# A change to a kernel

A Trainium2 kernel in raw Bass. Each change is traced through the code before it is run; then its result is given, and at the end why.

## The inputs

From the reference program:

~~~python
kernel_name = 'mk_seq_postln_d1_jaxref_r2_db3043'
_drawn_inputs = setup_inputs
def setup_inputs(seed: int=0):
    np.random.seed(seed)
    _w = jnp.asarray
    def _L0_attn_setup():
        import jax, jax.numpy as jnp
        import numpy as np
        import math
        D_MODEL = 512
        NHEAD = 16
        M = 128
        D_K = D_MODEL // NHEAD
        EPS = 1e-06
        def create_orf(key, d_k, m):
            k1, k2 = jax.random.split(key)
            n_blocks = math.ceil(m / d_k)
            blocks = jax.random.normal(k1, (n_blocks, d_k, d_k), dtype=jnp.float32)
            q, _ = jnp.linalg.qr(blocks)
            scale = jnp.linalg.norm(jax.random.normal(k2, (m, d_k), dtype=jnp.float32), axis=1)
            return scale[:, None] * q.reshape(-1, d_k)[:m]
        def feature_map(x, orf):
            m, d_k = orf.shape
            proj = x @ orf.T / d_k ** 0.25
            norm = jnp.sum(x * x, axis=-1, keepdims=True) / (2.0 * math.sqrt(d_k))
            return (jnp.exp(proj - norm) + EPS) / math.sqrt(m)
        key = jax.random.key(seed)
        ks = jax.random.split(key, 10)
        s = 1.0 / math.sqrt(D_MODEL)
        inp = {'x': jax.random.normal(ks[0], (4, 2048, D_MODEL), dtype=jnp.float32)}
        names = ['q', 'k', 'v', 'o']
        for i, n in enumerate(names):
            inp[f'W{n}'] = jax.random.uniform(ks[1 + 2 * i], (D_MODEL, D_MODEL), dtype=jnp.float32, minval=-s, maxval=s)
            inp[f'b{n}'] = jax.random.uniform(ks[2 + 2 * i], (D_MODEL,), dtype=jnp.float32, minval=-s, maxval=s)
        inp['orf'] = create_orf(ks[9], D_K, M)
        return inp
    _L0_attn_in = _L0_attn_setup()
    def _L0_ffn_setup():
        import jax, jax.numpy as jnp
        import numpy as np
        EPS = 1e-05
        @jax.custom_vjp
        def ste_quantize(w):
            scale = jnp.maximum(jnp.mean(jnp.abs(w)), EPS)
            return jnp.clip(jnp.round(w / scale), -1.0, 1.0)
        def _ste_fwd(w):
            return (ste_quantize(w), None)
        def _ste_bwd(_, g):
            return (g,)
        ste_quantize.defvjp(_ste_fwd, _ste_bwd)
        key = jax.random.key(seed)
        k1, k2 = jax.random.split(key)
        x = jax.random.normal(k1, (8, 4096, 512), dtype=jnp.float32)
        weight = jax.random.normal(k2, (512, 512), dtype=jnp.float32) * 0.02
        return {'x': x, 'weight': weight}
    _L0_ffn_in = _L0_ffn_setup()
    _d = {'L0_attn_x': _L0_attn_in['x'], 'L0_attn_Wq': _L0_attn_in['Wq'], 'L0_attn_bq': _L0_attn_in['bq'], 'L0_attn_Wk': _L0_attn_in['Wk'], 'L0_attn_bk': _L0_attn_in['bk'], 'L0_attn_Wv': _L0_attn_in['Wv'], 'L0_attn_bv': _L0_attn_in['bv'], 'L0_attn_Wo': _L0_attn_in['Wo'], 'L0_attn_bo': _L0_attn_in['bo'], 'L0_attn_orf': _L0_attn_in['orf'], 'L0_ffn_weight': _L0_ffn_in['weight']}
    _x0 = _d['L0_attn_x']
    _d['L0_attn_x'] = jax.random.normal(jax.random.fold_in(jax.random.key(seed), 1), (8, 1024, 512), dtype=_x0.dtype)
    del _x0
    return _d
def setup_inputs(seed=0):
    import zlib
    import numpy as np
    out = dict(_drawn_inputs(seed))
    spreads = {}
    factors = {}
    for name, (base, spread) in spreads.items():
        noise = np.random.default_rng([zlib.crc32(name.encode()), seed]).standard_normal(out[name].shape)
        drawn = base * np.exp(spread * noise) if base else spread * noise
        out[name] = jnp.asarray(drawn.astype(out[name].dtype))
    for name, factor in factors.items():
        out[name] = (out[name] * factor).astype(out[name].dtype)
    return out
~~~

## The kernel

This version passes the check below. Parts that the changes do not touch are left out, as marked.

~~~python
import math
from contextlib import ExitStack
import concourse.bass as bass
from concourse import mybir
F32, F32R = mybir.dt.float32, mybir.dt.float32r
ACT, ALU = mybir.ActivationFunctionType, mybir.AluOpType
B, L, D, H, DH, M = 8, 1024, 512, 16, 32, 128
P = 128
KT = D // P
TT = L // P
HG = 4
NG = H // HG
NU = 2 * NG
HALF = L // 2
EPS, LN_EPS, W_EPS = 1e-6, 1e-5, 1e-5
C_EXP = DH ** -0.25
A_SQ = math.sqrt(1.0 / (2.0 * math.sqrt(DH)) / C_EXP)
QK = 3 * DH + 1
WARM = 24
KK = 2 * DH + 2
def is_key(u):
    return u % 2 == 0
def unit_stages(b, u):
    g = u // 2
    def later(k):
        n = NU * b + u + k
        return (n // NU, n % NU) if n < NU * B else None
    def project(unit, h, part):
        return [("P", *unit, h, part)] if unit else []
    def take(kind, unit, h):
        return [(kind, *unit, h)] if unit else []
    def f(*tiles):
        return [("F", b, u, n) for n in tiles]
    def xt(*tiles):
        return [("XT", b + 1, t) for t in tiles] if b + 1 < B else []
    two, three = later(2), later(3)
    p = [project(two, 0, 1), project(two, 1, 0), project(two, 1, 1), project(three, 0, 0)]
    s0, s1, l0, l1, q0, q1 = (take(kind, two, h) for kind in "SLQ" for h in range(2))
    norm = [("N", *two)] if two else []
    lift = [("LIFT", *two), ("NL", *two)] if two else []
    if is_key(u):
        st = [[("ST", b - 1, t)] if u == 0 and b else [] for t in (TT - 2, TT - 1)]
        half = [("G", b, g, r) for r in range(4)]
        if u == 0:
            seq = f(0, 1) + p[1] + s0 + l0 + f(2, 3) + q0 + st[0] + p[2] + f(4, 5) + half + s1 + l1 + f(6, 7) + q1 + norm + lift
            seq += st[1] + p[3]
        else:
            seq = f(0, 1) + p[0] + f(2, 3) + p[1] + s0 + l0 + f(4, 5) + q0 + half + p[2] + f(6, 7) + s1 + l1 + q1 + norm + lift + p[3]
        if u == 0 and b == 0:
            seq += [("WA", 0, k) for k in range(KT)]
        if u == 2 and b == 0:
            seq += [("WF", 0, 1)]
        if u == 2 and 0 < b < B - 1:
            seq += [("LX", b + 1, t) for t in range(4)]
        return seq
    kv = [("G", b, g, r) for r in range(4, 8)]
    if u < NU - 1:
        seq = p[0] + f(0, 1)
        if u == 1 and b == 0:
            seq += [("WS", 0)]
        if b + 1 == B and u == NU - 3:
            seq += p[1] + s0 + l0 + kv + f(2, 3) + p[2] + f(4, 5) + s1 + q0 + [("KVT", b, g)] + f(6, 7) + l1 + [("GG", b, g, 0)] + q1 + norm + lift
            seq += [("GG", b, g, 1), ("R", b, g, 0)] + [("LR", b, t) for t in range(4)]
        elif u < NU - 3:
            seq += kv + f(2, 3) + p[1] + [("KVT", b, g)] + s0 + l0 + f(4, 5) + p[2] + f(6, 7) + s1 + q0 + [("GG", b, g, 0)]
            seq += l1 + p[3] + [("R", b, g, 0), ("GG", b, g, 1)] + q1 + norm + lift
        else:
            seq += xt(0) + kv + f(2, 3) + p[1] + [("KVT", b, g)] + s0 + l0 + xt(1, 2) + f(4, 5) + xt(3)
            seq += [("LX", b + 1, t) for t in range(4, TT) if b + 1 < B] + p[2] + [("GG", b, g, 0), ("R", b, g, 0)] + q0
            seq += s1 + xt(4) + f(6, 7) + xt(5) + l1 + p[3] + xt(6, 7) + [("GG", b, g, 1)] + q1 + norm + lift
            seq += [("LR", b, t) for t in range(4)]
        seq += [("R", b, g, 1)] if b + 1 < B or u < NU - 3 else []
        if u == 1 and b == 0:
            seq += [("WF", 0, 0)]
        if u == 3 and b == 0:
            seq.insert(seq.index(("L", 0, 5, 0)) + 1, ("WF", 0, 2))
            seq += [("WF", 0, 3)] + [("LX", 1, t) for t in range(4)]
        return seq
    if b + 1 == B:
        seq = [("AG", b, k, 0) for k in range(3)] + f(0, 1, 2) + kv + f(3) + [("KVT", b, g)] + f(4, 5) + [("A", b, 0), ("A", b, 1)]
        seq += [("OK", b, 0, k) for k in range(3)] + [("R", b, g - 1, 1), ("GG", b, g, 0), ("R", b, g, 0, 0), ("AG", b, g, 0, 0)] + f(6, 7)
        seq += [("OK", b, 1, k) for k in range(3)]
        seq += [("R", b, g, 0, 1), ("AG", b, g, 0, 1), ("OK", b, 0, 3), ("LN", b, 0), ("OK", b, 1, 3), ("LN", b, 1), ("A", b, 2), ("A", b, 3)]
        seq += [("GG", b, g, 1)] + [("OK", b, 2, k) for k in range(KT)] + [("LN", b, 2), ("Y", b, 0), ("A", b, 4)]
        return seq + [("LR", b, t) for t in range(4, TT)]
    v0 = [("V", b + 1, 0)] if two else []
    seq = p[0] + f(0, 1) + kv + f(2, 3) + p[1] + [("KVT", b, g)] + s0 + l0 + f(4, 5) + [("GG", b, g, 0)] + q0 + [("R", b, g, 0, 0)]
    seq += p[2] + f(6, 7) + s1 + l1 + [("A", b, 0), ("A", b, 1)] + v0 + [("R", b, g, 0, 1), ("GG", b, g, 1)]
    return seq + [("LR", b, t) for t in range(4, TT)]
def last_output_stages(b):
    def o(t, *chunks):
        return [("OK", b, t, k) for k in chunks or range(KT)]
    g = NG - 1
    seq = o(3) + [("AG", b, k, 1) for k in range(3)] + [("R", b, g, 1, 0), ("AG", b, g, 1, 0), ("YT", b, 0), ("LN", b, 3), ("Y", b, 1)]
    seq += [("A", b, 5)] + o(4, 0, 1, 2) + [("YT", b, 1), ("FF", b, 0), ("R", b, g, 1, 1), ("AG", b, g, 1, 1), ("Y", b, 2)]
    seq += [("A", b, 6), ("A", b, 7)]
    for t in range(4, TT):
        seq += o(t, 3) + [("LN", b, t)] + (o(t + 1, 0, 1, 2) if t + 1 < TT else []) + [("YT", b, t - 2), ("ST", b, t - 4), ("Y", b, t - 1), ("FF", b, t - 3)]
    seq += [("YT", b, TT - 2), ("ST", b, TT - 4), ("Y", b, TT - 1), ("FF", b, TT - 3), ("YT", b, TT - 1), ("FF", b, TT - 2)]
    return seq + [("ST", b, TT - 3), ("FF", b, TT - 1), ("ST", b, TT - 2), ("ST", b, TT - 1)]
def output_stages(b):
    more = b + 1 < B
    if not more:
        return last_output_stages(b)
    def v(t):
        return [("V", b + 1, t)]
    seq = [("O", b, 0), ("LN", b, 0), ("A", b, 2), ("R", b, NG - 1, 1, 0), ("O", b, 1), ("LN", b, 1), ("Y", b, 0), ("A", b, 3)]
    seq += [("O", b, 2), ("YT", b, 0), ("LN", b, 2), ("Y", b, 1)] + v(1) + [("FF", b, 0), ("YT", b, 1)]
    for t in range(3, TT):
        seq += ([("A", b, t + 1)] if t + 1 < TT else []) + [("O", b, t), ("LN", b, t), ("Y", b, t - 1), ("ST", b, t - 3)]
        seq += [("FF", b, t - 2)] + v(t - 1) + [("YT", b, t - 1)]
        if t == 3:
            seq += [("R", b, NG - 1, 1, 1)]
        if t == 4:
            seq += [("Q", b + 1, 1, 1), ("N", b + 1, 1)]
    seq += [("Y", b, TT - 1)] + v(TT - 1) + [("FF", b, TT - 2), ("ST", b, TT - 3), ("YT", b, TT - 1)]
    return seq + [("P", b + 1, 2, 0, 0), ("P", b + 1, 2, 0, 1), ("LIFT", b + 1, 1), ("FF", b, TT - 1), ("NL", b + 1, 1)]
def projected(u, h):
    return [("P", 0, u, h, 0), ("P", 0, u, h, 1), ("S", 0, u, h), ("L", 0, u, h), ("Q", 0, u, h)]
def first(kind, *tiles):
    return [(kind, 0, t) for t in tiles]
PROLOGUE = [("W", 0, 0, 0), ("W", 0, 0, 1)] + first("XT", 0) + [("W", 0, 0, 2), ("W", 0, 0, 3)] + first("LW", 1)
PROLOGUE += first("XT", 1, 2, 3) + first("V", 0) + first("W", 1) + first("LW", 2)
PROLOGUE += first("XT", 4) + first("V", 1) + first("XT", 5, 6, 7) + first("V", 2) + [("C", 0, 0), ("C", 0, 1)] + first("V", 3)
PROLOGUE += projected(0, 0)[:4] + [("W", 0, 2, 0), ("W", 0, 2, 1)] + projected(0, 1)[:4] + [("W", 0, 2, 2), ("W", 0, 2, 3)]
PROLOGUE += first("V", 4) + [("Q", 0, 0, 0), ("Q", 0, 0, 1), ("N", 0, 0), ("LIFT", 0, 0), ("NL", 0, 0)]
PROLOGUE += projected(1, 0) + first("V", 5) + projected(1, 1) + [("N", 0, 1), ("LIFT", 0, 1), ("NL", 0, 1)] + first("V", 6)
PROLOGUE += [("BO", 0)] + first("W", 3) + first("V", 7) + first("LW", 3) + [("P", 0, 2, 0, 0), ("P", 0, 2, 0, 1)]
SCHEDULE = list(PROLOGUE)
for _b in range(B):
    for _u in range(NU):
        SCHEDULE += unit_stages(_b, _u)
    SCHEDULE += output_stages(_b)
RING = {"V": (0, 1), "P": (0, 1), "O": (0, 1), "FF": (0, 1), "F": (2, 3, 4), "YT": (2, 3, 4)}
def ring(stage):
    if stage[0] == "OK":
        return (0, 1) if stage[2] < 2 else (0, 1, 2, 3, 4)
    if stage[0] in ("YT", "FF") and stage[1] + 1 == B:
        return (0, 1, 2, 3, 4)
    return RING.get(stage[0])
def bank_uses(seq):
    at = {stage: n for n, stage in enumerate(seq)}
    last = [(-1, None)] * 5
    held, out = {}, []
    for n, stage in enumerate(seq):
        if stage[0] in ("S", "L"):
            out.append((held[("P", *stage[1:], 0)], None))
        elif stage[0] == "LN":
            out.append((held.get(("O", *stage[1:]), held.get(("OK", *stage[1:], 0))), None))
        elif stage[0] == "P" and stage[4]:
            out.append((held[(*stage[:4], 0)], None))
        elif stage[0] == "OK" and stage[3]:
            out.append((held[(*stage[:3], 0)], None))
        elif ring(stage) is None:
            out.append((None, None))
        else:
            bank = min(ring(stage), key=lambda k: last[k][0])
# ... lines 158 to 162 left out
def attention_kernel(nc, x, xt, wq, wk, wv, wo, wff, bias, bo, orf, out):
    x_tiles = x.rearrange("b (t p) d -> b t p d", p=P)
    xt_tiles = xt.rearrange("b t p (k c) -> b t p k c", k=KT)
    out_tiles = out.rearrange("b (t p) d -> b t p d", p=P)
    ctx = ExitStack()
    with ctx:
        def sb(name, shape, dt=F32):
            return ctx.enter_context(nc.sbuf_tensor(name, shape, dt))
        def sem(name):
            return ctx.enter_context(nc.semaphore(name))
        WH = {w: sb(f"W{w}_hi", [P, KT, D], F32R) for w in "qkvo"}
        WL = {w: sb(f"W{w}_lo", [P, KT, D], F32R) for w in "qkvo"}
        WT3 = sb("W_ternary", [P, KT, D], F32R)
        XH, XL = sb("x_hi", [P, KT, L], F32R), sb("x_lo", [P, KT, L], F32R)
        VA = sb("values_then_attention", [P, TT, D])
        ST = sb("stacks", [P, 2, 4 * L], F32R)
        EH, EL = sb("unit_hi", [P, 2, L], F32R), sb("unit_lo", [P, 2, L], F32R)
        SQ = sb("squares", [P, L])
        FE = sb("features", [P, 8, HG, M + 1])
        XR = sb("rows", [P, 4, D])
        BO = sb("out_bias", [P, D])
        ident = sb("ident", [P, P])
        WQS = sb("orf_query", [P, HG, M], F32R)
        MA = sb("orf_key_a", [P, 2 * M], F32R)
        MB = sb("orf_key_b", [P, 2, 2 * M], F32R)
        ones = sb("ones", [P, P])
        KVS = sb("kv_ksum", [P, 2, 2 * P])
        KVT = sb("kv_ksum_t", [P, 2 * P])
        TQ, NT = sb("squares_turned", [P, HALF]), sb("norms_turned", [P, DH])
        NN = sb("norm_rows", [P, 2, 2, DH], F32R)
        DR = sb("den", [P, 2, HALF])
        DT = sb("dens_turned", [P, 16 * (DH + 2)])
        cols = sb("cols", [P, 128])
        def col(a, n=1):
            return cols[:, a:a + n]
        BC, ABC, BVC = col(0, NU), col(NU, NU), col(2 * NU, KT)
        EPSL, EXPO, EV = col(21), col(22), col(23)
        NSUM = col(96, DH)
        SC, HS, NHS = col(25), col(26), col(27)
        RSUM, CC, WSUM = col(28, 2 * NG), col(36, 2 * NG), col(44, KT)
        turned = DT[:, :].rearrange("p (a c) -> p a c", c=DH + 2)
        by_token = [col(64 + 16 * h, 16) for h in range(2)]
        stats = sb("stats", [P, 2, 4, 12])
        def ln(kind, t, a, n=1):
            return stats[:, kind, t % 4, a:a + n]
        PS = [ctx.enter_context(nc.psum_tensor(f"ps{i}", [P, 512], F32)) for i in range(8)]
        ND, DN = PS[5:7], PS[7]
        class Signal:
            def __init__(self, name, per, credit=0, step=1):
                self.sem, self.per, self.credit, self.step = sem(name), per, credit, step
            def nth(self, batch, k):
                return (self.credit + k + batch * self.per) * self.step
        t_v, t_p = Signal("v_done", TT), Signal("p_done", 2 * NU)
        t_kvt = Signal("kvt_done", NG, 1)
        t_f, t_g, t_gg = Signal("f_done", 8 * NU, 9), Signal("g_done", 8 * NG), Signal("gg_done", 2 * NG, 1)
        t_o, t_yt, t_ff = Signal("o_done", TT), Signal("yt_done", TT), Signal("ff_done", TT, 1)
        a_xhi, a_v, a_p = Signal("x_hi_ready", TT), Signal("v_ready", TT), Signal("unit_hi_sq_ready", 4 * NU)
        a_exp, a_kc = Signal("features_ready", 8 * NU), Signal("kv_copied", 3 * NG)
        a_c = Signal("eps_sums_ready", 2 * NG)
        a_ahi = Signal("a_hi_ready", TT)
        a_y, a_yhi, a_out = Signal("y_ready", TT), Signal("y_hi_ready", TT), Signal("out_ready", TT)
        v_xlo, v_plo, v_n = Signal("x_lo_ready", 4, 4), Signal("unit_lo_ready", 2 * NU), Signal("norms_ready", 3 * NU, 2)
        v_sq, v_ns = Signal("squares_read", 2 * NU, 2), Signal("squares_summed", 2 * NU, 2)
        v_ks = Signal("features_added", 7 * NG)
        v_kvc = Signal("kv_ready", NG)
        v_dt, v_dr = Signal("den_turned", 2 * NG, 1), Signal("den_steps", 2 * 2 * NG)
        v_rc, v_a = Signal("reciprocal_ready", 2 * NG, 0, 2), Signal("attention_ready", 2 * NG, 2, 2)
        v_alo, v_ylo = Signal("a_lo_ready", TT, TT), Signal("y_lo_ready", TT, 2)
        v_ln = [Signal("ln1_steps", 3 * TT, 1), Signal("ln2_steps", 3 * TT, 4)]
# ... lines 232 to 239 left out
        def x_split(b, t):
            if b == 0:
                return v_xlo.sem, t + 1
            return (v_xlo.sem, v_xlo.nth(b, t + 1)) if t < 4 else (g_xlo.sem, g_xlo.nth(b - 1, t - 3))
        KEY_LIFTS, QUERY_LIFTS = 10, 12
        lifted = [Signal("keys_lifted", NG * KEY_LIFTS, 1, 16), Signal("queries_lifted", NG * QUERY_LIFTS, 1, 16)]
        n_lifted = [Signal("norms_lifted_even", HG * NG, 0, 16), Signal("norms_lifted_odd", HG * NG, 0, 16)]
        def unit_lifted(eng, b, u):
            sig, count = lifted[u % 2], (KEY_LIFTS if is_key(u) else QUERY_LIFTS) * (u // 2 + 1)
            eng.wait_ge(sig.sem, sig.nth(b, count))
        def norms_lifted(eng, b, u):
            sig = n_lifted[u % 2]
            if b or u >= 0:
                eng.wait_ge(sig.sem, sig.nth(b, HG * (u // 2 + 1)))
        s_ld, s_k, s_act, s_pool = (sem(n) for n in ("setup_loaded", "setup_consts", "setup_w_hi", "setup_ones"))
        s_wlo, s_chain, s_cols, s_orf = (sem(n) for n in ("setup_w_lo", "setup_chain", "setup_columns", "setup_orf"))
        s_bvo, s_bo, s_abs, s_sum, s_scale, s_tern = (sem(n) for n in (
            "setup_bias_product", "setup_bias", "setup_w_abs", "setup_w_sum", "setup_w_scale", "setup_ternary"))
# ... lines 258 to 267 left out
        def x_stage(b, t):
            flat = XR[:, t % 4, :] if b else VA[:, t, :]
            return flat.rearrange("p (k c) -> p k c", k=KT)
        def normed(b, t):
            return XR[:, t % 4, :] if b + 1 < B else VA[:, t, :]
        last_hi, last_lo = (X[:, :, :].rearrange("p k (s d) -> p (k s) d", d=D) for X in (XH, XL))
        def group_tokens(g, at):
            t0, n = (4 * at[0], 4) if len(at) == 1 else (4 * at[0] + 2 * at[1], 2)
            return slice(t0, t0 + n), slice(P * g, P * (g + 1))
        def turned_rows(b, t):
            if b + 1 < B:
                return ST[:, 1, 2048:2560], ST[:, 1, 2560:3072]
            return last_hi[:, t, :], last_lo[:, t, :]
        def x_rows(t):
            return XR[:, t, :].rearrange("p (a m) -> p a m", a=HG) if t < 4 else FE[:, t - 4, :, 0:M]
# ... lines 283 to 295 left out
        BANKING = bank_uses(SCHEDULE)
        def steps():
            for stage, (bank, old) in zip(SCHEDULE, BANKING):
                ps = None if bank is None else PS[bank]
                yield stage[0], stage[1], stage[2:], ps, old
        block = ctx.enter_context(nc.Block())
        @block.sync
        def _(sp):
            def by_chunk(w):
                return w.rearrange("p (k o) -> p k o", k=KT)
            def load_x(b, t):
                sp.dma_start(x_stage(b, t), xt_tiles[b, t]).then_inc(d_xl[t].sem, 16)
# ... lines 308 to 319 left out
            def wait(semaphore, value):
                sp.wait_ge(semaphore, value)
                sp.sem_inc(s_pin, 1)
            def load_rows(b, t):
                sp.dma_start(x_rows(t), x_tiles[b, t].rearrange("p (a m) -> p a m", a=HG)).then_inc(d_xr[t].sem, 16)
            for kind, b, at, _, _ in steps():
                if kind == "LW":
                    n = at[0]
                    if n < 3:
                        wait(s_wlo, 4 * n)
                    else:
                        wait(s_wlo, 16)
                        wait(s_bvo, 1)
                    dst, src = ((raw["q"], wq), (raw["o"], wo), (raw_ff, wff))[n - 1]
# ... lines 334 to 343 left out
                elif kind == "LR":
                    t = at[0]
                    if t >= 4:
                        wait(t_gg.sem, t_gg.nth(b, 2 * NG))
                    elif b + 1 < B:
                        wait(*x_split(b + 1, t + 4))
# ... lines 350 to 386 left out
        def _(pool):
            filled = [1]
            def fill_where(t, base, pattern, cm, fill):
                pool.wait_ge(s_k, filled[0])
                filled[0] += 1
                nc.gpsimd.affine_select(out=t, in_=t, compare_op=ALU.not_equal, fill=fill, base=base,
                                        pattern=pattern, channel_multiplier=cm).then_inc(s_k, 1)
# ... lines 394 to 405 left out
            nc.gpsimd.memset(masks[3 * DH:QK], -1.0).then_inc(s_k, 1)
            pool.wait_ge(s_wlo, 12)
            nc.gpsimd.memset(FE[:, :, :, M:M + 1], 1.0).then_inc(s_pool, 1)
            def layer_scale(k, b, t):
                sig, n = g_ln[k], 3 * t
                pool.wait_ge(v_ln[k].sem, v_ln[k].nth(b, 3 * t + 3))
                nc.gpsimd.tensor_scalar(ln(k, t, 8), ln(k, t, 7), LN_EPS, None, ALU.add).then_inc(sig.sem, 1)
                pool.wait_ge(sig.sem, sig.nth(b, n + 1))
                nc.gpsimd.tensor_tensor(ln(k, t, 10), ln(k, t, 8), EXPO, ALU.pow).then_inc(sig.sem, 1)
                pool.wait_ge(sig.sem, sig.nth(b, n + 2))
                nc.gpsimd.tensor_scalar(ln(k, t, 11), ln(k, t, 6), ln(k, t, 10), -1.0, ALU.mult, ALU.mult).then_inc(sig.sem, 1)
            def wait(semaphore, value):
                pool.wait_ge(semaphore, value)
                pool.sem_inc(s_pin, 1)
            def lift_norms(b, u):
                slot = ST[:, u % 2, :].bitcast(F32)
                wait(t_f.sem, t_f.nth(b, 8 * (u - 1)))
                if u == 1:
                    wait(t_ff.sem, t_ff.nth(b, 0))
                wait(v_n.sem, v_n.nth(b, 3 * u + 3))
                for h in range(HG):
                    for part in range(1):
                        row, c = (2 * DH + 2 * part + h % 2, L * (2 + h // 2)) if is_key(u) else (3 * DH + part, L * h)
                        pool.dma_start(slot[row:row + 1, c:c + L].rearrange("o (t c) -> o t c", c=DH),
                                       NN[DH * h:DH * (h + 1), u % 2, part, :].bitcast(F32)).then_inc(n_lifted[u % 2].sem, 16)
            for kind, b, at, _, _ in steps():
                t = at[0] if at else 0
                if kind == "NL":
                    lift_norms(b, t)
                elif kind == "XT" and b and t >= 4:
                    c = slice(P * t, P * (t + 1))
                    pool.wait_ge(a_xhi.sem, a_xhi.nth(b, t + 1))
                    nc.gpsimd.tensor_tensor(XL[:, :, c], x_stage(b, t), XH[:, :, c].bitcast(F32),
                                            ALU.subtract).then_inc(g_xlo.sem, 1)
                elif kind == "A":
                    pool.wait_ge(d_xr[t].sem, d_xr[t].nth(b, 1))
                    if b + 1 == B and t < 2:
                        pool.wait_ge(v_kvc.sem, v_kvc.nth(b, NG))
                    elif b + 1 == B and t < 4:
                        pool.wait_ge(v_glo.sem, v_glo.nth(0, 5))
# ... lines 446 to 453 left out
        def _(act):
            for sig in d_st:
                act.sem_inc(sig.sem, sig.credit * sig.step)
            act.dma_start(BC, bias[:, 0:NU]).then_inc(s_ld, 16)
            act.dma_start(BVC, bias[:, NU:NU + KT]).then_inc(s_ld, 16)
            act.dma_start(orf_t, orf).then_inc(s_ld, 16)
            def split_hi(b, t):
                act.wait_ge(v_a.sem, v_a.nth(b, 6 + t // 4) + t % 4 // 2 + 1)
                if t < 2:
                    act.wait_ge(t_f.sem, t_f.nth(b, 8 * NU))
                else:
                    act.wait_ge(t_o.sem, t_o.nth(b, t - 1))
                nc.scalar.activation(ST[:, 1, D * (t % 2):D * (t % 2 + 1)], VA[:, t, :], ACT.Copy).then_inc(a_ahi.sem, 1)
            def apply_norm(k, b, t):
                act.wait_ge(g_ln[k].sem, g_ln[k].nth(b, 3 * t + 3))
                row = normed(b, t)
                nc.scalar.activation(row, row, ACT.Identity, scale=ln(k, t, 10), bias=ln(k, t, 11))\
                    .then_inc((a_y, a_out)[k].sem, 1)
            for kind, b, at, ps, _ in steps():
                u = at[0] if at else 0
                if kind == "W":
                    if u:
                        act.wait_ge(s_w[u - 1], 16)
                    for k in at[1:] or range(KT):
                        if u == 0:
                            act.wait_ge(s_wv[k], 16)
                        w = "vkqo"[u]
                        nc.scalar.activation(WH[w][:, k, :], raw[w][:, k, :], ACT.Copy).then_inc(s_act, 1)
                elif kind == "WA":
                    act.wait_ge(s_w[3], 16)
                    nc.scalar.activation(WT3[:, u, :], raw_ff[:, u, :], ACT.Abs, accum_out=WSUM[:, u:u + 1]).then_inc(s_abs, 1)
                elif kind == "XT":
                    act.wait_ge(d_xl[u].sem, d_xl[u].nth(b, 1))
                    if b:
                        act.wait_ge(t_p.sem, t_p.nth(b - 1, 2 * NU - 1 + u // 4))
                    nc.scalar.activation(XH[:, :, P * u:P * (u + 1)], x_stage(b, u), ACT.Copy).then_inc(a_xhi.sem, 1)
                elif kind == "V":
                    act.wait_ge(t_v.sem, t_v.nth(b, u + 1))
                    act.wait_ge(v_alo.sem, v_alo.nth(b, u + 1 - TT))
                    nc.scalar.activation(VA[:, u, :], ps[:, :], ACT.Copy).then_inc(a_v.sem, 1)
                elif kind == "S":
                    h, half = at[1], slice(HALF * at[1], HALF * (at[1] + 1))
                    if b == 0 and u == 0 and h == 0:
                        act.wait_ge(s_cols, 1)
                    act.wait_ge(t_p.sem, t_p.nth(b, 2 * u + h + 1))
                    if h == 0:
                        unit_lifted(act, b, u - 2)
                    nc.scalar.activation(EH[:, u % 2, half], ps[:, :], ACT.Identity, bias=BC[:, u:u + 1]).then_inc(a_p.sem, 1)
                    act.wait_ge(v_sq.sem, v_sq.nth(b, 2 * (u - 1) + h + 1))
                    nc.scalar.activation(SQ[:, half], ps[:, :], ACT.Square, bias=ABC[:, u:u + 1],
                                         scale=A_SQ).then_inc(a_p.sem, 1)
                elif kind == "F":
# ... lines 506 to 531 left out
                elif kind == "KVT":
                    act.wait_ge(a_kc.sem, a_kc.nth(b, 3 * u + 3))
                    act.wait_ge(v_dr.sem, v_dr.nth(b, 4 * u))
                    nc.scalar.activation(turned[:, :, DH], RSUM[:, 2 * u + 1:2 * u + 2].broadcast_to([P, 16]), ACT.Copy,
                                         scale=EPS).then_inc(a_c.sem, 1)
                    nc.scalar.activation(CC[:, 2 * u:2 * u + 1], RSUM[:, 2 * u:2 * u + 1], ACT.Copy, scale=EPS).then_inc(a_c.sem, 1)
                elif kind == "A" and b + 1 < B:
                    split_hi(b, u)
                elif kind == "AG":
                    tiles, c = group_tokens(u, at[1:])
                    if len(at) == 2:
                        act.wait_ge(v_a.sem, v_a.nth(b, 2 * u + at[1] + 1))
                        act.wait_ge(t_p.sem, t_p.nth(b, 2 * NU))
                    else:
                        act.wait_ge(v_a.sem, v_a.nth(b, 2 * u + at[1]) + at[2] + 1)
# ... lines 547 to 559 left out
        def _(dve):
# ... lines 561 to 563 left out
            def link(ins):
                chain[0] += 1
                ins.then_inc(s_chain, 1)
                dve.wait_ge(s_chain, chain[0])
            def constant_columns():
                dve.wait_ge(s_k, 5)
                dve.wait_ge(s_ld, 16 * 3)
                nc.vector.tensor_scalar(ABC, BC, A_SQ, None, ALU.mult)
                for k in range(KT):
                    last = nc.vector.tensor_scalar(bv_rep[:, P * k:P * (k + 1)], ones[:, :], BVC[:, k:k + 1], None, ALU.mult)
                last.then_inc(s_cols, 1)
# ... lines 575 to 593 left out
            def weight_scale():
                dve.wait_ge(s_sum, 1)
                link(nc.vector.reduce_sum(SC, ND[1][:, 0:KT], axis=mybir.AxisListType.X))
                link(nc.vector.tensor_scalar(SC, SC, 1.0 / (D * D), W_EPS, ALU.mult, ALU.max))
                link(nc.vector.tensor_scalar(HS, SC, 0.5, None, ALU.mult))
                nc.vector.tensor_scalar(NHS, SC, -0.5, None, ALU.mult).then_inc(s_scale, 1)
            def ternary(k):
                dve.wait_ge(s_scale, 1)
                link(nc.vector.tensor_scalar(WT3[:, k, :], raw_ff[:, k, :], NHS, None, ALU.is_lt))
                nc.vector.scalar_tensor_tensor(out=WT3[:, k, :], in0=raw_ff[:, k, :], scalar=HS, in1=WT3[:, k, :].bitcast(F32),
                                               op0=ALU.is_gt, op1=ALU.subtract).then_inc(s_tern, 1)
            def layer_stats(k, b, t, source):
                sig, row, n = v_ln[k], normed(b, t), 3 * t
                source().then_inc(sig.sem, 1)
                dve.wait_ge(sig.sem, sig.nth(b, n + 1))
                nc.vector.bn_stats(ln(k, t, 0, 6), row).then_inc(sig.sem, 1)
                dve.wait_ge(sig.sem, sig.nth(b, n + 2))
                dve.sem_inc(s_pin, 1)
                nc.vector.bn_aggr(ln(k, t, 6, 2), ln(k, t, 0, 6)).then_inc(sig.sem, 1)
            def add_features(b, g, r):
                if r == 0:
                    return
                dve.wait_ge(a_exp.sem, a_exp.nth(b, 16 * g + r + 1))
                total = DR[:, 0, :].rearrange("p (a m) -> p a m", a=HG)
                if r == 1:
                    dve.wait_ge(v_a.sem, v_a.nth(b, max(2 * g - 1, 0)))
                    ins = nc.vector.tensor_tensor(total, FE[:, 0, :, 0:M], FE[:, 1, :, 0:M], ALU.add)
                else:
                    dve.wait_ge(v_ks.sem, v_ks.nth(b, 7 * g + r - 1))
                    ins = nc.vector.tensor_tensor(total, total, FE[:, r, :, 0:M], ALU.add)
                ins.then_inc(v_ks.sem, 1)
            def split_lo(b, t):
                dve.wait_ge(a_ahi.sem, a_ahi.nth(b, t + 1))
                nc.vector.tensor_tensor(ST[:, 1, 1024 + D * (t % 2):1024 + D * (t % 2 + 1)], VA[:, t, :],
                                        ST[:, 1, D * (t % 2):D * (t % 2 + 1)].bitcast(F32), ALU.subtract).then_inc(v_alo.sem, 1)
            for kind, b, at, ps, _ in steps():
                u = at[0] if at else 0
                if kind == "W":
                    for k in at[1:] or range(KT):
                        w = "vkqo"[u]
                        dve.wait_ge(s_act, 4 * u + k + 1)
                        nc.vector.tensor_tensor(WL[w][:, k, :], raw[w][:, k, :], WH[w][:, k, :].bitcast(F32),
                                                ALU.subtract).then_inc(s_wlo, 1)
                elif kind == "C":
                    (constant_columns, constant_rows)[u]()
# ... lines 639 to 644 left out
                elif kind == "WF":
                    ternary(u)
                elif kind == "XT" and (b == 0 or u < 4):
                    dve.wait_ge(a_xhi.sem, a_xhi.nth(b, u + 1))
                    c = slice(P * u, P * (u + 1))
                    nc.vector.tensor_tensor(XL[:, :, c], x_stage(b, u), XH[:, :, c].bitcast(F32),
                                            ALU.subtract).then_inc(v_xlo.sem, 1)
                elif kind == "L":
                    h, half = at[1], slice(HALF * at[1], HALF * (at[1] + 1))
                    dve.wait_ge(a_p.sem, a_p.nth(b, 2 * (2 * u + h) + 2))
                    if h == 0:
                        unit_lifted(dve, b, u - 2)
                    nc.vector.scalar_tensor_tensor(out=EL[:, u % 2, half], in0=ps[:, :], scalar=BC[:, u:u + 1],
                                                   in1=EH[:, u % 2, half].bitcast(F32), op0=ALU.add,
                                                   op1=ALU.subtract).then_inc(v_plo.sem, 1)
                elif kind == "Q":
                    h, half = at[1], slice(HALF * at[1], HALF * (at[1] + 1))
                    n = 2 * u + h
                    dve.wait_ge(a_p.sem, a_p.nth(b, 2 * n + 2))
                    dve.wait_ge(v_ns.sem, v_ns.nth(b, n))
                    nc.vector.transpose(TQ[:, :], SQ[:, half]).then_inc(v_sq.sem, 1)
                    dve.wait_ge(v_sq.sem, v_sq.nth(b, n + 1))
                    if h == 0:
# ... lines 668 to 683 left out
                elif kind == "F" and is_key(u):
                    add_features(b, u // 2, at[1])
                elif kind == "GG":
                    g, h = u, at[1]
                    n, den = 2 * (2 * g + h), by_token[h]
                    dve.wait_ge(t_gg.sem, t_gg.nth(b, 2 * g + h + 1))
                    dve.wait_ge(v_a.sem, v_a.nth(b, 2 * g + h - 1))
                    nc.vector.transpose(turned[:, :, 0:DH], DN[:, :].rearrange("p (a c) -> p a c", c=DH)).then_inc(v_dt.sem, 1)
                    dve.wait_ge(v_dt.sem, v_dt.nth(b, 2 * g + h + 1))
                    dve.wait_ge(a_c.sem, a_c.nth(b, 2 * g + 2))
                    nc.vector.reduce_sum(den, turned[:, :, DH - 1:DH + 1], axis=mybir.AxisListType.X).then_inc(v_dr.sem, 1)
                    dve.wait_ge(v_dr.sem, v_dr.nth(b, n + 1))
                    nc.vector.reciprocal(den, den).then_inc(v_dr.sem, 1)
                elif kind == "R":
                    g, h = u, at[1]
                    dve.wait_ge(v_dr.sem, v_dr.nth(b, 2 * (2 * g + h) + 2))
                    parts = [at[2]] if len(at) > 2 else [0, 1]
                    t0, t1 = 2 * parts[0], 2 * parts[-1] + 2
                    den = DR[:, h, P * t0:P * t1]
                    n = HG * (t1 - t0)
                    of_tokens = by_token[h][:, HG * t0:HG * t1].unsqueeze(2).broadcast_to([P, n, DH])
                    nc.vector.transpose(den.rearrange("p (a c) -> p a c", c=DH), of_tokens).then_inc(v_rc.sem, len(parts))
                    dve.wait_ge(v_rc.sem, v_rc.nth(b, 2 * g + h) + parts[-1] + 1)
                    nc.vector.scalar_tensor_tensor(
                        out=VA[:, 4 * h + t0:4 * h + t1, P * g:P * (g + 1)],
                        in0=ND[h][:, P * t0:P * t1].rearrange("p (t c) -> p t c", c=P),
                        scalar=CC[:, 2 * g:2 * g + 1], in1=den.rearrange("p (t c) -> p t c", c=P),
                        op0=ALU.add, op1=ALU.mult).then_inc(v_a.sem, len(parts))
                elif kind == "A" and b + 1 < B:
                    split_lo(b, u)
                elif kind == "AG":
                    tiles, c = group_tokens(u, at[1:])
                    dve.wait_ge(a_ghi.sem, a_ghi.nth(0, groups.index(at) + 1))
                    nc.vector.tensor_tensor(last_lo[:, tiles, c], VA[:, tiles, c], last_hi[:, tiles, c].bitcast(F32),
                                            ALU.subtract).then_inc(v_glo.sem, 1)
                elif kind == "LN":
                    dve.wait_ge(t_o.sem, t_o.nth(b, u + 1))
                    dve.wait_ge(g_xb.sem, g_xb.nth(b, u + 1))
                    if u >= 4 and b + 1 < B:
                        dve.wait_ge(d_st[u % 4].sem, d_st[u % 4].nth(b, 1))
                    elif u >= 4:
                        dve.wait_ge(a_y.sem, a_y.nth(b, u - 3))
                    layer_stats(0, b, u, lambda: nc.vector.tensor_tensor(
                        normed(b, u).rearrange("p (a m) -> p a m", a=HG), ps[:, :].rearrange("p (a m) -> p a m", a=HG),
                        x_rows(u), ALU.add))
                elif kind == "YT":
                    dve.wait_ge(a_yhi.sem, a_yhi.nth(b, u + 1))
                    hi, lo = turned_rows(b, u)
                    nc.vector.tensor_tensor(lo, ps[:, :], hi.bitcast(F32), ALU.subtract).then_inc(v_ylo.sem, 1)
                elif kind == "FF":
                    dve.wait_ge(t_ff.sem, t_ff.nth(b, u + 1))
                    if u >= 4 and b + 1 == B:
                        dve.wait_ge(a_out.sem, a_out.nth(b, u - 3))
                    row = normed(b, u)
                    layer_stats(1, b, u, lambda: nc.vector.scalar_tensor_tensor(
                        out=row, in0=ps[:, :], scalar=SC, in1=row, op0=ALU.mult, op1=ALU.add))
        @block.tensor
        def _(pe):
            for sig in (t_kvt, t_f, t_gg, t_ff):
                pe.sem_inc(sig.sem, sig.credit)
            mm = nc.tensor.matmul
            pe.wait_ge(s_ones, 1)
            for _ in range(WARM):
                mm(DN[:, 0:P], ones[:, :], ones[:, :], start=True, stop=True)
            def products(out, terms):
                for n, (a, b) in enumerate(terms):
                    last = mm(out, a, b, start=(n == 0), stop=(n == len(terms) - 1))
                return last
            for kind, b, at, ps, old in steps():
                u = at[0] if at else 0
                if old is not None:
                    sig, value = old_bank(old)
                    pe.wait_ge(sig.sem, value)
                if kind == "BO":
                    pe.wait_ge(s_cols, 1)
                    pe.wait_ge(s_w[2], 16)
                    for k in range(KT):
                        last = mm(DN[:, :], bv_rep[:, P * k:P * (k + 1)], raw["o"][:, k, :], start=(k == 0), stop=(k == KT - 1))
                    last.then_inc(s_bvo, 1)
                elif kind == "WS":
                    pe.wait_ge(s_abs, KT)
                    mm(ND[1][:, 0:KT], ones[:, :], WSUM, start=True, stop=True).then_inc(s_sum, 1)
                elif kind == "V":
                    c = slice(P * u, P * (u + 1))
                    pe.wait_ge(*x_split(b, u))
                    for k in range(KT):
                        if b == 0 and u == 0:
                            pe.wait_ge(s_wlo, k + 1)
                        mm(ps[:, :], XH[:, k, c], WH["v"][:, k, :], start=(k == 0), stop=False)
                        mm(ps[:, :], XH[:, k, c], WL["v"][:, k, :], start=False, stop=False)
                        last = mm(ps[:, :], XL[:, k, c], WH["v"][:, k, :], start=False, stop=(k == KT - 1))
                    last.then_inc(t_v.sem, 1)
                elif kind == "P":
                    w, g, h, part = "kq"[u % 2], u // 2, at[1], at[2]
                    o, c = slice(P * g, P * (g + 1)), slice(HALF * h, HALF * (h + 1))
                    if u == 0 and part == 0:
                        pe.wait_ge(a_xhi.sem, a_xhi.nth(b, 4 * h + 4))
                    elif u == 0:
                        pe.wait_ge(*x_split(b, 4 * h + 3))
                    if b == 0 and u < 2 and h == 0:
                        pe.wait_ge(s_wlo, 7 + 4 * u + part)
                    terms = [t for k in range(KT) for t in ((WH[w][:, k, o], XH[:, k, c]), (WL[w][:, k, o], XH[:, k, c]))]
                    terms += [(WH[w][:, k, o], XL[:, k, c]) for k in range(KT)]
                    for n in range(6 * part, 6 * part + 6):
                        last = mm(ps[:, :], *terms[n], start=(n == 0), stop=(n == len(terms) - 1))
                    if part:
                        last.then_inc(t_p.sem, 1)
                elif kind == "F":
                    r = at[1]
                    if r == 0:
                        if b == 0 and u == 0:
                            pe.wait_ge(s_orf, 1)
                        unit_lifted(pe, b, u)
                        norms_lifted(pe, b, u)
                    slot = ST[:, u % 2, :]
                    if is_key(u):
                        for p in range(2):
                            at_a, at_b = L * p + P * r, L * (2 + p) + P * r
                            last = products(ps[:, 256 * p:256 * (p + 1)], [(slot[:, at_a:at_a + P], MA[:, :]),
                                                                          (slot[0:KK, at_b:at_b + P], MB[0:KK, p, :])])
                    else:
                        h, half = r % 4, r // 4
                        c = L * h + HALF * half
                        last = mm(ps[:, :], WQS[0:QK, h, :], slot[0:QK, c:c + HALF], start=True, stop=True)
                    last.then_inc(t_f.sem, 1)
                elif kind == "G":
                    r, kv = at[1], ND[0]
                    pe.wait_ge(a_exp.sem, a_exp.nth(b, 16 * u + r + 1))
                    if u == 0:
                        pe.wait_ge(a_v.sem, a_v.nth(b, r + 1))
                        if b == 0 and r == 0:
                            pe.wait_ge(s_pool, 1)
                    if r == 0:
                        pe.wait_ge(v_a.sem, v_a.nth(b, max(2 * u - 1, 0)))
                    for h in range(HG):
                        rows = slice(DH * h, DH * (h + 1))
                        last = mm(kv[rows, 0:M + 1], VA[:, r, P * u + DH * h:P * u + DH * (h + 1)], FE[:, r, h, :],
                                  start=(r == 0), stop=(r == 7), tile_position=(0, DH * h), skip_group_check=True)
                    if r == 7:
                        pe.wait_ge(v_ks.sem, v_ks.nth(b, 7 * u + 7))
                        for h in range(HG):
                            rows = slice(DH * h, DH * (h + 1))
                            last = mm(kv[rows, 2 * M:3 * M], ones[:, 0:DH], DR[:, 0, M * h:M * (h + 1)],
                                      start=False, stop=True, tile_position=(0, DH * h), skip_group_check=True)
                    last.then_inc(t_g.sem, 1)
                elif kind == "KVT":
                    pe.wait_ge(a_kc.sem, a_kc.nth(b, 3 * u + 3))
                    pe.wait_ge(v_dt.sem, v_dt.nth(b, 2 * u))
                    if b == 0 and u == 0:
                        pe.wait_ge(s_bo, 1)
                    nc.tensor.transpose(DN[:, 0:P], KVT[:, 0:M], ident[:, :])
                    nc.tensor.transpose(DN[:, P:2 * P], KVT[:, M:2 * M], ident[:, :]).then_inc(t_kvt.sem, 1)
                elif kind == "GG":
                    g, half = u, at[1]
                    if half == 0:
                        pe.wait_ge(v_kvc.sem, v_kvc.nth(b, g + 1))
                    else:
                        pe.wait_ge(v_a.sem, v_a.nth(b, 2 * g))
                        if b == 0 and g == 0:
                            pe.wait_ge(s_scale, 1)
                    pe.wait_ge(v_dt.sem, v_dt.nth(b, 2 * g + half))
                    pe.wait_ge(a_exp.sem, a_exp.nth(b, 16 * g + 8 + 4 * half + 4))
                    for bank, c in ((DN, P), (ND[half], 0)):
                        for h in range(HG):
                            last = mm(bank[DH * h:DH * (h + 1), :], KVS[:, g % 2, c + DH * h:c + DH * (h + 1)],
                                      FE[:, HG * half + h, :, 0:M], start=True, stop=True, tile_position=(0, DH * h))
                    last.then_inc(t_gg.sem, 1)
                elif kind == "O":
                    pe.wait_ge(a_ahi.sem, a_ahi.nth(b, u + 1))
                    if b == 0 and u == 0:
                        pe.wait_ge(s_wlo, 16)
                    ah = ST[:, 1, D * (u % 2):D * (u % 2 + 1)]
                    al = ST[:, 1, 1024 + D * (u % 2):1024 + D * (u % 2 + 1)]
                    for n, (k, w) in enumerate((k, w) for k in range(KT) for w in (WH["o"], WL["o"])):
                        mm(ps[:, :], ah[:, P * k:P * (k + 1)], w[:, k, :], start=(n == 0), stop=False)
                    pe.wait_ge(v_alo.sem, v_alo.nth(b, u + 1))
                    for k in range(KT):
                        last = mm(ps[:, :], al[:, P * k:P * (k + 1)], WH["o"][:, k, :], start=False, stop=(k == KT - 1))
                    last.then_inc(t_o.sem, 1)
                elif kind == "OK":
                    k = at[1]
                    part = (k, u // 4) if k < NG - 1 else (k, u // 4, u % 4 // 2)
                    pe.wait_ge(a_ghi.sem, a_ghi.nth(0, groups.index(part) + 1))
                    a_hi, a_lo = (X[:, u, P * k:P * (k + 1)] for X in (last_hi, last_lo))
                    mm(ps[:, :], a_hi, WH["o"][:, k, :], start=(k == 0), stop=False)
                    mm(ps[:, :], a_hi, WL["o"][:, k, :], start=False, stop=False)
                    pe.wait_ge(v_glo.sem, v_glo.nth(0, groups.index(part) + 1))
                    last = mm(ps[:, :], a_lo, WH["o"][:, k, :], start=False, stop=(k == KT - 1))
                    if k == KT - 1:
                        last.then_inc(t_o.sem, 1)
# ... lines 874 to 889 left out
def kernel(**inputs):
# ... lines 891 to 894 left out
    def given(name):
        return _np.ascontiguousarray(inputs["L0_" + name])
    def weight(name):
        return _np.ascontiguousarray(given(name).T.reshape(KT, P, D).transpose(1, 0, 2)).reshape(P, KT * D)
    def columns(name):
        return given(name).reshape(KT, P).T
    x = given("attn_x")
    xt = x.reshape(B, TT, P, KT, P).transpose(0, 1, 4, 3, 2).reshape(B, TT, P, KT * P)
    bias = _np.zeros((P, NU + KT), _np.float32)
    bias[:, 0:NU:2], bias[:, 1:NU:2], bias[:, NU:] = columns("attn_bk"), columns("attn_bq"), columns("attn_bv")
    laid_out = {"x": x, "x_t": xt, "Wq_t": weight("attn_Wq"), "Wk_t": weight("attn_Wk"), "Wv_t": weight("attn_Wv"),
                "Wo_t": weight("attn_Wo"), "ffn_t": weight("ffn_weight"), "bias_columns": bias, "bo": given("attn_bo"),
                "orf_t": _np.tile(given("attn_orf").T, (4, 1))}
    nc = _bacc.Bacc("TRN2", target_bir_lowering=False, num_devices=1, dynamic_dma_scratch_size=4096)
    arrays, args = {}, []
    for name, a in laid_out.items():
        a = _np.ascontiguousarray(a)
        arrays["in_" + name] = a
        args.append(nc.dram_tensor("in_" + name, a.shape, _mybir.dt.from_np(a.dtype), kind="ExternalInput").ap())
    args.append(nc.dram_tensor("out_0", (B, L, D), _mybir.dt.float32, kind="ExternalOutput").ap())
# ... lines 915 to 918 left out
~~~

## The check

Each version is built for the chip and then run in the instruction-level simulator with its race detector on. The run must end, and the outputs must be finite and agree with the reference within bounds. A version can fail by a data race, a semaphore race, a deadlock, NaN or inf, wrong values, a read of memory that it has not written, or a refusal by the build. The simulator fills memory that was never written with NaN and refuses most reads of bytes that still belong to an earlier tile. The race detector takes semaphore waits and drains, with what follows from them, as order. Queue order serves between TensorE's matmuls and transposes, except in the row-tile case below; on another engine it does not order a compute instruction's write after an earlier compute instruction's read, whatever the distance. It also counts as data races, when nothing orders them, two engines on one PSUM bank and 32-partition quadrant, reads included; two matmuls from different row tiles of one tiling mode into one bank and quadrant; and two Pool instructions in which different Q7 cores both read or both write the same 16 partitions, the cores being counted from each operand's start partition. A wait on an engine's compute instruction covers its earlier compute instructions. Most reads of SBUF or PSUM bytes last written under another tensor's name are refused, padding included.

## Change 1, to the kernel above

~~~diff
--- before.py
+++ after.py
@@ -20,6 +20,8 @@
 KK = 2 * DH + 2
 def is_key(u):
     return u % 2 == 0
+def joined(b, g):
+    return g < (NG - 1 if b + 1 < B else 1)
 def unit_stages(b, u):
     g = u // 2
     def later(k):
@@ -45,7 +47,8 @@
             seq = f(0, 1) + p[1] + s0 + l0 + f(2, 3) + q0 + st[0] + p[2] + f(4, 5) + half + s1 + l1 + f(6, 7) + q1 + norm + lift
             seq += st[1] + p[3]
         else:
-            seq = f(0, 1) + p[0] + f(2, 3) + p[1] + s0 + l0 + f(4, 5) + q0 + half + p[2] + f(6, 7) + s1 + l1 + q1 + norm + lift + p[3]
+            deferred, turned = ([("GG", b, g - 1, 1)], [("R", b, g - 1, 1)]) if joined(b, g - 1) else ([], [])
+            seq = p[0] + f(0, 1) + p[1] + f(2, 3) + deferred + half + s0 + l0 + f(4, 5) + turned + q0 + p[2] + f(6, 7) + s1 + l1 + q1 + norm + lift + p[3]
         if u == 0 and b == 0:
             seq += [("WA", 0, k) for k in range(KT)]
         if u == 2 and b == 0:
@@ -63,13 +66,12 @@
             seq += [("GG", b, g, 1), ("R", b, g, 0)] + [("LR", b, t) for t in range(4)]
         elif u < NU - 3:
             seq += kv + f(2, 3) + p[1] + [("KVT", b, g)] + s0 + l0 + f(4, 5) + p[2] + f(6, 7) + s1 + q0 + [("GG", b, g, 0)]
-            seq += l1 + p[3] + [("R", b, g, 0), ("GG", b, g, 1)] + q1 + norm + lift
+            seq += l1 + p[3] + [("R", b, g, 0)] + q1 + norm + lift
         else:
             seq += xt(0) + kv + f(2, 3) + p[1] + [("KVT", b, g)] + s0 + l0 + xt(1, 2) + f(4, 5) + xt(3)
             seq += [("LX", b + 1, t) for t in range(4, TT) if b + 1 < B] + p[2] + [("GG", b, g, 0), ("R", b, g, 0)] + q0
-            seq += s1 + xt(4) + f(6, 7) + xt(5) + l1 + p[3] + xt(6, 7) + [("GG", b, g, 1)] + q1 + norm + lift
+            seq += s1 + xt(4) + f(6, 7) + xt(5) + l1 + p[3] + xt(6, 7) + q1 + norm + lift
             seq += [("LR", b, t) for t in range(4)]
-        seq += [("R", b, g, 1)] if b + 1 < B or u < NU - 3 else []
         if u == 1 and b == 0:
             seq += [("WF", 0, 0)]
         if u == 3 and b == 0:
@@ -776,14 +778,16 @@
                 elif kind == "P":
                     w, g, h, part = "kq"[u % 2], u // 2, at[1], at[2]
                     o, c = slice(P * g, P * (g + 1)), slice(HALF * h, HALF * (h + 1))
-                    if u == 0 and part == 0:
+                    if u == 0 and part == 0 and b:
                         pe.wait_ge(a_xhi.sem, a_xhi.nth(b, 4 * h + 4))
-                    elif u == 0:
+                    elif u == 0 and part == int(b > 0):
                         pe.wait_ge(*x_split(b, 4 * h + 3))
                     if b == 0 and u < 2 and h == 0:
-                        pe.wait_ge(s_wlo, 7 + 4 * u + part)
-                    terms = [t for k in range(KT) for t in ((WH[w][:, k, o], XH[:, k, c]), (WL[w][:, k, o], XH[:, k, c]))]
-                    terms += [(WH[w][:, k, o], XL[:, k, c]) for k in range(KT)]
+                        pe.wait_ge(s_wlo, 6 + 4 * u + 2 * part)
+                    terms = [t for k in range(KT) for t in (
+                        (WH[w][:, k, o], XH[:, k, c]), (WL[w][:, k, o], XH[:, k, c]), (WH[w][:, k, o], XL[:, k, c]))]
+                    if b and u == 0:
+                        terms = [t for n, t in enumerate(terms) if n % 3 < 2] + terms[2::3]
                     for n in range(6 * part, 6 * part + 6):
                         last = mm(ps[:, :], *terms[n], start=(n == 0), stop=(n == len(terms) - 1))
                     if part:
~~~

### Trace

1. The hunks in order.
   - Hunk 1 adds `joined(b, g)`: g < 3 when b < 7, and g < 1 when b = 7.
   - Hunk 2 reorders the key units u = 2, 4, 6. It adds `deferred` = GG(b, g-1, 1) and `turned` = R(b, g-1, 1) where `joined(b, g-1)` holds. Touched, among others: PS banks 0-4, DN, ND[1], FE slots 4-7, DR half 1, and the counters of t_gg, v_dt, v_dr, v_rc, v_a.
   - Hunk 3 removes GG(b, g, 1) from the `u < NU - 3` branch (u = 1, 3) and from the `else` branch (u = 5, b < 7). It also removes the common line appending R(b, g, 1).
   - Hunk 4 changes the waits and product order of P: XH, XL, WH, WL, s_wlo, a_xhi, x_split.

2. Hunk 4, batch 0. For u = 0 the first test now needs b, so it is false. The second has `part == int(b > 0)` = 0, so part 0 waits `x_split(0, 4*h+3)`, that is v_xlo ≥ 4h+4. DVE made each x_lo after waiting `a_xhi`, so this wait covers XH too. Part 1 follows on the same queue and reads no further tokens.
   Weights: terms 0-5 now use k = 0, 1 and need WL chunks 0 and 1. DVE's `s_wlo` gives v counts 1-4, k 5-8, q 9-12. The waits `6 + 4*u + 2*part` are 6 and 8 for k, 10 and 12 for q, which are exactly the chunks read. This place closes.

3. Hunk 4, later batches. For b > 0 and u = 0 the comprehension and `terms[2::3]` are both evaluated on the old list before rebinding: eight high-x terms, then four XL terms. Part 0 reads terms 0-5 (XH only) behind `a_xhi`; part 1 reads 6-11, XL included, behind `x_split`. At h = 1 that is tile 7, signalled by g_xlo, made in order on Pool. Units u > 0 read XL early, but PE has already passed both u = 0 waits of that batch. The twelve products are the same set, so `start` at n = 0 and `stop` at n = 11 hold.

4. Hunk 2, banks 0 and 1. At u = 2 the order is P(4,0,1), F0, F1, P(4,1,0), F2, F3, deferred GG, G0-3, S, L for half 0, and so on. P(4,0) already holds its bank from the preceding unit's `p[3]`; P(4,1,0) takes the other. P(4,1,1) reuses the held bank. `p[3]` comes after `s0 + l0`, so the bank it takes over has its readers earlier in the schedule. `old_bank` and part of `bank_uses` are left out; the printed order gives no conflict.

5. Does deferring GG(b, g-1, 1) past the next key unit's start break DN or ND? In `R`, half 0 of group g-1 has run before; G(g, 0) waits `v_a.nth(b, 2g-1)`, which is R(g-1, 0), so ND[0] is free. DN is next written by KVT(g), which waits `v_dt.nth(b, 2g)`, that is the transpose of GG(g-1, 1). R(g-1, 1) writes DR[:, 1], while `total` uses DR[:, 0]. KVS is read in slot (g-1) % 2, and group g writes the other. For b < 7 these close.

6. FE slots 4-7: deferred GG reads query features there, and key tiles r = 4-7 overwrite them. On PE GG is placed before F(4), and ACT's overwriting needs a wait that covers GG, on t_gg or on F(4) itself, in the F branch, whose lines are left out. Nothing is decided from them.

7. Are the moved stages put back for every group? Removed from the printed branches:
   - b < 7: groups 0, 1, 2 (u = 1, 3, 5). `joined(b, g-1)` at u = 2, 4, 6 tests 0, 1, 2 against 3: all true, so all three return.
   - b = 7: u = 1 and u = 3 both satisfy `u < NU - 3` (5), so groups 0 and 1 lose GG(7, g, 1) and R(7, g, 1). u = 5 takes its own branch and keeps GG(7, 2, 1); its R(7, 2, 1) remains in u = 7 as `("R", b, g - 1, 1)`.
   - Re-added for b = 7: u = 2 tests joined(7, 0) = 0 < 1, true. u = 4 tests joined(7, 1) = 1 < 1, false. u = 6 tests joined(7, 2), false, which is right.
   So GG(7, 1, 1) and R(7, 1, 1) occur nowhere. `unit_stages` and `last_output_stages` are printed in full, and neither supplies them.

8. What follows in batch 7? `v_dt` is one credit plus one increment per GG, eight per batch. Entering batch 7 it is worth 1 + 56 = 57. GG(7,0,0), GG(7,0,1) and GG(7,1,0) bring it to 60. G(7, 2, 0) waits on `v_a.nth(7, 3)`: the R stages (0,0), (0,1), (1,0) satisfy that. Then at u = 5 PE reaches KVT(7, 2): `pe.wait_ge(v_dt.sem, v_dt.nth(b, 2 * u))` with u = 2 demands 1 + 4 + 56 = 61. The value is 60.

9. Can anything later raise v_dt to 61? The next increment is DVE's GG(7, 2, 0), which first waits for `t_gg` from PE's GG(7, 2, 0), queued behind the KVT that is stuck. PE therefore never moves. ACT is short as well: its KVT(7, 2) waits `v_dr.nth(7, 8)`, but only three GG stages, six increments, have run in this batch. DVE's GG(7, 2, 0) would also want `t_gg.nth(7, 5)`, out of reach with three counted. All sides are held.

10. Could another failure come earlier? Batches 0-6 keep every GG and R, counts per batch are unchanged, and steps 2-5 show their waits still naming the right occurrence. WS writes ND[1] at u = 1 of batch 0, and GG(0, 0, 1) waits `s_scale` before writing it; DVE reads ND[1] in `weight_scale` before that increment, so this also closes. The hidden F waits could at worst stall the queue sooner or expose FE, which is a possibility, not a finding.

11. Forecast: the certain fault is the dropped GG(7, 1, 1) with R(7, 1, 1) in the last batch. It leaves v_dt one short at KVT(7, 2), and PE, ACT and DVE should wait for ever. The unseen F wait on FE is only a possible earlier difference. Deadlock is expected.

Verdict before the run: it deadlocks (chance of passing: 3 in 100).

### Result

The version deadlocked.

~~~text
DeadlockException: Deadlock detected!
simulate(): machine quiescent with 38 timeline(s) still parked — deadlock:
  core 0 I-11122: parked on SemWait { wait: SyncWait { sync_type: semaphore, id: 112, ant_name: Some("features_ready"), wait_mode: sem_ge_imm, wait_value: Some(485), wait_reg: None }, receive_overhead_ns: 11 }
  core 0 I-1510: parked on SemWait { wait: SyncWait { sync_type: semaphore, id: 103, ant_name: Some("f_done"), wait_mode: sem_ge_imm, wait_value: Some(497), wait_reg: None }, receive_overhead_ns: 0 }
  core 0 I-19899: parked on SemWait { wait: SyncWait { sync_type: semaphore, id: 112, ant_name: Some("features_ready"), wait_mode: sem_ge_imm, wait_value: Some(485), wait_reg: None }, receive_overhead_ns: 29 }
~~~

## Trying a fix

Step 7's missing GG(7, 1, 1) is the fault. `features_ready` 485 = 448 + 37 needs F(7, 4, 4); `f_done` 497 = 9 + 448 + 40 needs F(7, 4, 7). ACT likely stalls at step 6's hidden t_gg wait, before KVT; 35 timelines are cut. `joined` must admit group 1.

~~~diff
--- before.py
+++ after.py
@@ -22,5 +22,5 @@
     return u % 2 == 0
 def joined(b, g):
-    return g < (NG - 1 if b + 1 < B else 1)
+    return g < (NG - 1 if b + 1 < B else NG - 2)
 def unit_stages(b, u):
     g = u // 2
~~~

`joined(7, 1)` becomes true, so u = 4 of batch 7 emits GG(7, 1, 1) and R(7, 1, 1) as in earlier batches; group 2 stays excluded, so nothing appears twice. Eight GG stages restore v_dt 61 and v_dr for KVT(7, 2). The risk is that the last batch's different u = 5 order, never reached by the failed run, hides a second fault. Its printed waits on v_a, v_dt and v_dr are all satisfied by earlier stages, which outweighs that risk. Chance of passing: 88 in 100.

The patched version passed the check.

The pass confirms that the patch cures the fault: batch 7 issues both stages again, in unit 4, with no hunk taken back; it was not run on a chip. "`joined` must admit group 1" is too strong: issuing both stages in unit 3 of that batch would also supply them. "Eight GG stages restore v_dt 61" is the batch's total; the fourth reaches 61. ACT's t_gg wait stays a guess at left-out lines.

## Why change 1 failed

The deciding rule comes from the code: a counted wait never ends when an increment that it counts is dropped and the next one lies behind that wait, as GG(7,2,0) does here. Before the change, units 1 and 3 issued the second half's GG and R in their own lists in every batch, the last included; the predicate on that R held for both units. A chip would hang likewise: the Trainium skill on hangs names unsatisfiable semaphore waits.

The trace in hindsight. The forecast was right about the deadlock. Step 7 decided it, by listing which GG and R stages return in each batch and finding GG(7,1,1) and R(7,1,1) nowhere.

Step 8, "at u = 5 PE reaches KVT(7, 2)", is false. `f_done` below 497 means that PE had not finished F(7,4,7), so it stopped in unit 4. The arithmetic of that step, 61 wanted against 60, is correct for a later wait. Step 9, "queued behind the KVT that is stuck", falls with it: PE is parked earlier, likely on 485 through the left-out `old_bank`. Step 11, "one short at KVT(7, 2)", names the wrong stopping place for the same reason.

Steps 6 and 10 left the hidden F waits open, and the result fits the earlier stall that step 10 allowed. Step 4 rested partly on the omitted `bank_uses` and `old_bank`. The patched version passed, so the check found no second fault behind this one.

To carry over. When a change moves schedule stages from one unit to the next under a predicate, list for the ordinary and the last batch every (group, half) removed and every one re-added. Then take the earliest wait that counts the missing one's increment, waits before slot reuse included, as the likely stall.
